# A change to a kernel

A Trainium2 kernel in raw Bass. Each change is traced through the code before it is run; then its result is given, and at the end why.

## The inputs

The reference program's inputs, by name, type and shape:

~~~text
L0_attn_hidden_states: float32 [1, 2048, 512]
L0_attn_q_w: float32 [512, 512]
L0_attn_q_b: float32 [512]
L0_attn_k_w: float32 [512, 512]
L0_attn_k_b: float32 [512]
L0_attn_v_w: float32 [512, 512]
L0_attn_v_b: float32 [512]
L0_attn_o_w: float32 [512, 512]
L0_attn_o_b: float32 [512]
L0_ffn_sw1: float32 [256, 512]
L0_ffn_swg: float32 [256, 512]
L0_ffn_sw2: float32 [512, 256]
L0_ffn_rw1: float32 [16, 256, 128]
L0_ffn_rwg: float32 [16, 256, 128]
L0_ffn_rw2: float32 [16, 128, 256]
L0_ffn_Wg: float32 [16, 512]
L0_ffn_Wdown: float32 [128, 512]
L0_ffn_Wup: float32 [512, 128]
L0_ffn_biases: float32 [16]
L1_attn_w_qkv: float32 [512, 1536]
L1_attn_w_out: float32 [512, 512]
L1_attn_q_gamma: float32 [32]
L1_attn_k_gamma: float32 [32]
L1_ffn_w_router: float32 [512]
L1_ffn_wq: float32 [512, 2048]
L1_ffn_bq: float32 [2048]
L1_ffn_wk: float32 [512, 1024]
L1_ffn_bk: float32 [1024]
L1_ffn_wv: float32 [512, 1024]
L1_ffn_bv: float32 [1024]
L1_ffn_wo: float32 [2048, 512]
L1_ffn_w_gate: float32 [512, 2048]
L1_ffn_w_up: float32 [512, 2048]
L1_ffn_w_down: float32 [2048, 512]
L1_ffn_ln1_w: float32 [512]
L1_ffn_ln2_w: float32 [512]
~~~

## The kernel

This version passes the check below. Parts that the changes do not touch are left out, as marked.

~~~python
from contextlib import ExitStack
import numpy as np
import concourse.bass as bass
from concourse import mybir
P = 128
F32 = mybir.dt.float32
F32R = mybir.dt.float32r
BF16 = mybir.dt.bfloat16
U32 = mybir.dt.uint32
I32 = mybir.dt.int32
ALU = mybir.AluOpType
ACT = mybir.ActivationFunctionType
AX = mybir.AxisListType.X
T = 2048
D = 512
NT = T // P
NC = D // P
TB = 512
NB = T // TB
BT = TB // P
BANK = 512
# ... lines 22 to 36 left out
        self.eng, self.sem, self.n = eng, sem, 0
# ... lines 38 to 42 left out
    last = None
# ... lines 44 to 47 left out
        last = pe.matmul(out, al, bh, start=False, stop=stop and end, **kw)
    return last
def mm32(pe, out, parts, start=True, stop=True, **kw):
    last = None
    for n, (a, b) in enumerate(parts):
        last = pe.matmul(out, a, b, start=start and n == 0, stop=stop and n == len(parts) - 1, **kw)
# ... lines 54 to 97 left out
    def __init__(self, G, M, tag, jobs, cols=1024, ring=2, stage=None, first=0, held=0):
        self.ring, self.first, self.held = ring, first, held
# ... lines 100 to 112 left out
    def load(self, queue, first=0, end=None):
# ... lines 114 to 136 left out
def stage_keys(nc, G, I, S, weights):
# ... lines 138 to 149 left out
    G.wt_out = G.sem("kv_wtout")
    RING = 4
# ... lines 152 to 156 left out
    with ExitStack() as stack:
# ... lines 158 to 169 left out
        def eT(b):
            return X[0:EXPERTS, b * BT, :]
        def wT(b):
            return X[0:EXPERTS, b * BT + 1, :]
# ... lines 174 to 200 left out
        def _(pe):
# ... lines 202 to 220 left out
            def values(t):
                if t >= 1:
                    pe.wait_ge(v_ready, t)
                mm3(pe, pss[V], [(x(t, c), w("v", c)) for c in range(NC)]).then_inc(v_mm, 1)
            def logits(b):
                if b >= 1:
                    pe.wait_ge(p1, b)
                pe.wait_ge(lo_ready, (b + 1) * BT)
# ... lines 229 to 231 left out
            def sums_of(t):
                pe.wait_ge(kp_ready, t + 1)
                pe.wait_ge(v_ready, t + 1)
                for g in range(NC):
                    last = pe.matmul(sum_of(g), kp[:, t % 2, g * P:(g + 1) * P], vv[:, t % 2, g, :],
                                     start=t == 0 and g in (0, NC - 1), stop=t == NT - 1, skip_group_check=True)
                last.then_inc(kv_done, 1)
# ... lines 239 to 243 left out
            for t in range(NT):
# ... lines 245 to 249 left out
                values(t)
                if t >= 1:
                    sums_of(t - 1)
# ... lines 253 to 259 left out
                if t == GATES:
                    pe.wait_ge(p1, NB)
                    for n in range(NT):
                        cols = slice((n % BT) * P, (n % BT + 1) * P)
                        last = pe.transpose(pss[SMALL][:, n * EXPERTS:(n + 1) * EXPERTS], eT(n // BT)[:, cols],
                                            G.ident[0:EXPERTS, 0:EXPERTS])
                    last.then_inc(ez_mm, 1)
                if TURNED <= t:
                    b = t - TURNED
                    if b < NB:
                        pe.wait_ge(gate_done, 1)
                        wait(pe, wt_sb, b)
                        for k in range(BT):
                            last = pe.transpose(pss[SMALL][0:EXPERTS, k * P:(k + 1) * P], gw[:, b * BT + k, :], G.ident[:, :])
                        last.then_inc(wt_mm, 1)
            sums_of(NT - 1)
# ... lines 276 to 339 left out
        def _(dve):
# ... lines 341 to 351 left out
            def scales(g):
# ... lines 353 to 355 left out
                dve.scalar_tensor_tensor(shift[:, cols], mv[:, cols, 0], -1.0, rstd[:, cols], ALU.mult, ALU.mult
# ... lines 357 to 361 left out
            def gates():
# ... lines 363 to 376 left out
                chain.done(dve.tensor_tensor(gw[:, :, :], gp[:, :, :], grep[:, :, :], ALU.mult))
                chain.done(dve.reduce_sum(gsum[:, :], gw[:, :, :], axis=AX))
                chain.done(dve.reciprocal(ginv[:, :], gsum[:, :]))
                chain.done(dve.tensor_scalar(ginv[:, :], ginv[:, :], ROUTE_SCALE, None, ALU.mult))
                dve.tensor_tensor(gz[:, :, :], gp[:, :, :], ginv[:, :].unsqueeze(2).to_broadcast([P, NT, EXPERTS]),
                                  ALU.mult).then_inc(share_ready, 1)
            def roots():
# ... lines 384 to 387 left out
                chain.done(dve.tensor_tensor(gbias[:, :, :], gbias[:, :, :], gz[:, :, :], ALU.mult))
                chain.done(dve.tensor_tensor(groot[:, :, :], groot[:, :, :], gbias[:, :, :], ALU.add))
                dve.scalar_tensor_tensor(gw[:, :, :], groot[:, :, :], 0.5, grep[:, :, :], ALU.mult, ALU.mult
# ... lines 391 to 430 left out
        G.sum_of = sum_of
# ... lines 432 to 439 left out
def stage_experts(nc, G, I, S):
# ... lines 441 to 444 left out
    sums = G.sem("ex_sums")
    U = 2 * NB
    W = 2 * HID + 2 * LAT
    RING = 4
    LATE = 3
    with ExitStack() as stack:
# ... lines 451 to 462 left out
        G.acc = acc
# ... lines 464 to 486 left out
        def _(pe):
# ... lines 488 to 496 left out
            def gates(i, k):
# ... lines 498 to 503 left out
                if isinstance(i, int) and i == 0 and k == 0:
                    pe.wait_ge(sums, 1)
# ... lines 506 to 588 left out
        def _(dve):
            for g in range(NC):
                dve.tensor_tensor(G.kvb[:, g, :], G.sum_of(g)[:, 0:P], G.headmask[:, :], ALU.mult)
            for g in range(NC):
                last = dve.tensor_tensor(G.ksb[:, g, :], G.headmask[:, 0:P:HD],
                                         G.sum_of(g)[:, P:P + 1].to_broadcast([P, P // HD]), ALU.mult)
            last.then_inc(sums, 1)
# ... lines 596 to 599 left out
            def weigh(i, k):
# ... lines 601 to 606 left out
                dve.scalar_tensor_tensor(rw[:, k % 2, :], gate[k % 2][:, :], 0.0, wb[:, par, b * TB:(b + 1) * TB],
                                         ALU.max, ALU.mult).then_inc(rw_done, 1)
            def hidden(i, k):
# ... lines 610 to 613 left out
                dve.tensor_tensor(h[:, k % RING, :], up[k % 2][:, :], tt[:, k % 2, :], ALU.mult).then_inc(h_done, 1)
# ... lines 615 to 622 left out
                        queries.low(dve, QUERIES_AT.index(k), QUERIES_AT.index(k) + 1)
            looped(dve, EXPERTS // 2, body)
def stage_attend0(nc, G, I):
    q_mm, e_done, r_done, qp_done, z_mm, zi_done, zs_mm, at_done, link, b_in = (
        G.sem("at_" + n) for n in ("q_mm", "e", "r", "qp", "z_mm", "zi", "zs_mm", "at", "link", "b_in"))
    n_done, nqb_done, sums_made, pair_done, second_done = (G.sem("at_" + n) for n in ("n", "nqb", "sums", "pair", "second"))
    turned, kv_hi, kv_lo, m_mm, m_hi, m_lo = (G.sem("at_" + n) for n in ("turned", "kv_hi", "kv_lo", "m_mm", "m_hi", "m_lo"))
    G.u_mm = G.sem("o0_u_mm")
    acc_hi, acc_lo = G.sem("at_acc_hi"), G.sem("at_acc_lo")
    with ExitStack() as stack:
        M = Memory(nc, stack, "at_")
        qh, ql = G.wqh, G.wql
        oh, ol = M.sb("oh", [P, NC * D], F32R), M.sb("ol", [P, NC * D], F32R)
# ... lines 636 to 642 stand in the diff
        kvTh, kvTl = M.sb("kvTh", [P, NC, P], F32R), M.sb("kvTl", [P, NC, P], F32R)
        pair32, pairsel = M.sb("pair32", [P, NC, P]), M.sb("pairsel", [P, NC, P], F32R)
        second4, second = M.sb("second4", [P, NC]), M.sb("second", [P, 1])
        ks64 = M.sb("ks64", [P, NC, 2 * HD])
        zi = M.sb("zi", [P, TB])
        zh, zz = M.sb("zh", [P, TB], F32R), M.sb("zz", [P, 2, TB], F32R)
        G.clear_semaphores()
        block = stack.enter_context(nc.Block())
        UN = NB * NC
        TURN = 7
        def chunk(c):
            return slice(c * D, (c + 1) * D)
        def spread_bank(n):
# ... lines 656 to 661 left out
        def _(pe):
# ... lines 663 to 673 left out
            def sums(b):
                wait(pe, zi_done, b - 1)
                if b == TURN - 6:
                    pe.wait_ge(kv_lo, 1)
                for g in range(NC):
                    n = b * NC + g
                    pe.wait_ge(qp_done, n + 1)
                    if n == 0:
                        pe.wait_ge(sums_made, 5)
                    last = pe.matmul(G.ps[6 + b % 2][(g % 2) * 2 * HD:(g % 2 + 1) * 2 * HD, :], ks64[:, g, :], G.X[:, n, :],
                                     start=g < 2, stop=g >= 2)
                last.then_inc(z_mm, 1)
# ... lines 686 to 697 left out
            def folded(g):
                if g == 0:
                    pe.wait_ge(acc_lo, NB)
                    weights.ready(pe, 0)
                    pe.wait_ge(kv_lo, 1)
                wait(pe, m_lo, g - 1)
                mm3(pe, G.ps[2 + g % 2][:, :], [((kvTh[:, g, :], kvTl[:, g, :]), (oh[:, chunk(g)], ol[:, chunk(g)]))]
                    ).then_inc(m_mm, 1)
            def spread(b, g):
                n = b * NC + g
                if b < NB - 1:
                    wait(pe, at_done, n - 1)
                elif g >= 2:
                    pe.wait_ge(at_done, n - 3)
                if n == 0:
                    pe.wait_ge(acc_lo, 2)
                    pe.wait_ge(pair_done, 4)
                if g == 0:
                    pe.wait_ge(zi_done, b + 1)
                pe.matmul(spread_bank(n), pairsel[:, g, :], zz[:, b % 2, :], start=True, stop=True).then_inc(zs_mm, 1)
            for g in range(NC):
                queries(0, g)
                if g == 1:
                    turns()
            for b in range(NB - 1):
                for g in range(NC):
                    queries(b + 1, g)
                    if b >= 1:
                        spread(b - 1, g)
                    if g == 0:
                        sums(b)
            folded(0)
            folded(1)
            spread(NB - 2, 0)
# ... lines 732 to 749 stand in the diff
                act.activation(G.acch[:, b * TB:(b + 1) * TB], G.acc[b][:, :], ACT.Copy).then_inc(acc_hi, 1)
            act.wait_ge(b_in, 16)
            act.mul(nqb[:, :], qb[:, :], -1.0).then_inc(nqb_done, 1)
            act.wait_ge(nqb_done, 1)
            def features(b):
                for g in range(NC):
                    n = b * NC + g
                    act.wait_ge(q_mm, n + 1)
                    wait(act, qp_done, n - 1)
                    act.activation(e[:, n % 2, :], G.ps[4 + n % 2][:, :], ACT.Relu, bias=nqb[:, g:g + 1],
                                   scale=-1.0).then_inc(n_done, 1)
                    act.wait_ge(n_done, n + 1)
                    act.activation(e[:, n % 2, :], e[:, n % 2, :], ACT.Exp, scale=-1.0).then_inc(e_done, 1)
# ... lines 763 to 766 left out
            for b in range(NB - 1):
                features(b + 1)
                weights.high(act, cuts[b], cuts[b + 1])
# ... lines 770 to 774 left out
        def _(pool):
# ... lines 776 to 778 left out
            sums = G.ksb[:, :, :].rearrange("p (a b) j -> p a b j", b=2)
            for a in range(2):
                for m in (0, HD // 2):
                    pool.tensor_copy(twos[:, a, :, m + 4 * a:m + 4 * a + 4], sums[:, a, :, :]).then_inc(sums_made, 1)
# ... lines 783 to 796 left out
        def _(dve):
# ... lines 798 to 807 left out
            def inverses(b):
                dve.wait_ge(z_mm, b + 1)
                wait(dve, zs_mm, (b - 1) * NC)
                chain.done(dve.tensor_scalar_add(zi[:, :], G.ps[6 + b % 2], RMS_EPS))
                chain.done(dve.reciprocal(zi[:, :], zi[:, :]))
                chain.done(dve.tensor_copy(zh[:, :], zi[:, :]))
                if b == 0:
                    dve.wait_ge(second_done, 3)
                    chain.done(dve.reduce_sum(second[:, :], second4[:, :], axis=AX))
                dve.scalar_tensor_tensor(zz[:, b % 2, :], raw(zh[:, :]), second[:, :], zi[:, :], ALU.mult, ALU.add
                                         ).then_inc(zi_done, 1)
            def weighed(b, g):
                n = b * NC + g
                dve.wait_ge(zs_mm, n + 1)
                dve.tensor_tensor(G.X[:, n, :], spread_bank(n), G.X[:, n, :], ALU.mult).then_inc(at_done, 1)
            def folded(g):
                dve.wait_ge(m_hi, g + 1)
                dve.tensor_tensor(ql[:, chunk(g)], G.ps[2 + g % 2][:, :], raw(qh[:, chunk(g)]), ALU.subtract).then_inc(m_lo, 1)
            for g in range(NC):
                feature(0, g)
            dve.wait_ge(kv_hi, 1)
            dve.tensor_tensor(kvTl[:, :, :], G.ps[TURN].rearrange("p (g n) -> p g n", g=NC), raw(kvTh[:, :, :]), ALU.subtract
# ... lines 830 to 850 stand in the diff
    names = ("r", "t", "h", "hh", "hl", "ath", "atl", "o_mm", "x1")
    r_done, t_done, h_done, hh_done, hl_done, ath_done, atl_done, o_mm, x1_done = (G.sem("o0_" + n) for n in names)
    u_mm = G.u_mm
    x_in = [G.sem(f"o0_x_in{n}") for n in range(2)]
    xb_done, b_in, q_mm, kh_done, kl_done = (G.sem("o0_" + n) for n in ("xb", "b_in", "q_mm", "kh", "kl"))
    k_in = [G.sem(f"o0_k_in{c}") for c in range(NC)]
    kp_high, kp_low = G.sem("o0_kp_high"), G.sem("o0_kp_low")
    POOLED = 2
    var_ready, sd_ready, rstd_ready, xn_ready, xt_ready, hi_ready, lo_ready, res_ready, link = (
        G.sem("b_" + n) for n in ("var", "sd", "rstd", "xn", "xt", "hi", "lo", "res", "link"))
    wr_in, sc_done, r_stored, plus_ready = (G.sem("b_" + n) for n in ("wr_in", "sc", "r_stored", "plus"))
    RING = 4
    xn_stored = [G.sem(f"b_xn_stored{n}") for n in range(RING)]
    with ExitStack() as stack:
# ... lines 865 to 881 left out
        xn, wr, weighed = M.sb("xn", [P, RING, D]), M.sb("wr", [P, D]), M.sb("weighed", [P, D], BF16)
# ... lines 883 to 947 left out
        def _(pool):
# ... lines 949 to 952 left out
            def table(n):
                k, m = n // 2, n % 2
                pool.wait_ge(G.tab_in, 48)
                pool.tensor_tensor(G.tab[:, k, m, :, :], cs[m][:, :, :],
                                   gam[:, k, m, :].unsqueeze(1).to_broadcast([P, NT, HD]), ALU.mult).then_inc(G.tables, 1)
# ... lines 958 to 973 left out
        def _(pe):
# ... lines 975 to 984 left out
            def output(t):
                b, k = t // BT, t % BT
# ... lines 987 to 1017 left out
            for b in range(NB):
# ... lines 1019 to 1022 left out
                for k in range(BT):
                    t = b * BT + k
# ... lines 1025 to 1032 left out
        def _(act):
# ... lines 1034 to 1039 left out
            def highs(n):
                b, half = n // 2, n % 2
                act.wait_ge(h_done, n + 1)
                wait(act, o_mm, (b - 1) * BT)
# ... lines 1044 to 1059 left out
            def residual(t):
                act.wait_ge(xn_ready, t + 1)
                act.wait_ge(plus_ready, t + 1)
                act.activation(G.X[:, t, :], G.X[:, t, :], ACT.Identity, bias=shift[:, t % 2:t % 2 + 1],
                               scale=plus[:, t % 2:t % 2 + 1]).then_inc(res_ready, 1)
# ... lines 1065 to 1082 left out
            for t in range(NT):
                b, k = t // BT, t % BT
# ... lines 1085 to 1097 left out
                residual(t)
# ... lines 1099 to 1102 left out
        def _(dve):
            chain = Chain(dve, link)
            def gated(n):
                dve.wait_ge(t_done, n + 1)
                dve.wait_ge(u_mm, 2 * n + 2)
                dve.tensor_tensor(r[n % 2], G.ps[gate_bank(n) + 1][:, :], r[n % 2], ALU.mult).then_inc(h_done, 1)
# ... lines 1109 to 1118 left out
            def total(t):
                dve.wait_ge(o_mm, t + 1)
                dve.wait_ge(xb_done, t + 1)
                dve.wait_ge(atl_done, (t // BT + 1) * NC)
# ... lines 1123 to 1129 left out
            def scales(t):
# ... lines 1131 to 1134 left out
                dve.scalar_tensor_tensor(shift[:, s], mv[:, 0:1], -1.0, rstd[:, s], ALU.mult, ALU.mult
# ... lines 1136 to 1147 left out
            def score(t):
# ... lines 1149 to 1152 left out
                dve.scalar_tensor_tensor(weighed[:, :], xn[:, t % RING, :], 1.0, wr[:, :], ALU.mult, ALU.mult,
# ... lines 1154 to 1164 left out
            for t in range(NT):
                b, k = t // BT, t % BT
# ... lines 1167 to 1187 left out
def stage_qkv(nc, G, I, S):
# ... lines 1189 to 1194 left out
    G.qk_out, G.v_out = qk_out, v_out
    with ExitStack() as stack:
# ... lines 1197 to 1218 left out
        G.last_heads, G.last_values = store_heads, last_values
# ... lines 1220 to 1222 left out
        def _(sp):
# ... lines 1224 to 1236 left out
            for t in range(NT):
# ... lines 1238 to 1243 left out
                if t == BT:
# ... lines 1245 to 1250 left out
                if t % BT == 1 and t > BT:
                    first_pair(t // BT - 1)
# ... lines 1253 to 1255 left out
        def _(pe):
# ... lines 1257 to 1279 left out
            def values(t):
                wait(pe, v_sb, t - 1)
                if t == 0:
                    for c in range(NC):
                        pe.wait_ge(vwl_done, c + 1)
                        last = mm3(pe, G.ps[4], [(x(0, c), (w["v"][0][:, c * D:(c + 1) * D], w["v"][1][:, c * D:(c + 1) * D]))],
                                   start=c == 0, stop=c == NC - 1)
                    last.then_inc(v_mm, 1)
                else:
                    product(t, "v", 4 + t % 2).then_inc(v_mm, 1)
# ... lines 1290 to 1292 left out
            values(0)
# ... lines 1294 to 1296 left out
            values(1)
            transposes(1)
            for t in range(3, NT):
# ... lines 1300 to 1302 left out
                if t >= 4:
                    values(t - 2)
            values(NT - 2)
            transposes(NT - 1)
            values(NT - 1)
# ... lines 1308 to 1368 left out
        def _(pool):
            pool.memset(vs[:, :, :, HD:2 * HD], 1.0).then_inc(ones_done, 1)
            for t in range(NT):
                pool.wait_ge(rs_done, t + 1)
                for k in range(2):
                    pool.wait_ge(sum_done, 2 * t + k + 1)
                    wait(pool, yt_mm, 2 * (t - 1) + k + 1)
                    pool.tensor_tensor(y[:, k, :].rearrange("p (h d) -> p h d", h=H0),
                                       t2[:, k, :].rearrange("p (h d) -> p h d", h=H0),
                                       rs[:, t % 2, k, :].unsqueeze(2).to_broadcast([P, H0, HD]), ALU.mult).then_inc(y_done, 1)
# ... lines 1379 to 1384 left out
        def _(dve):
# ... lines 1386 to 1391 left out
            def means(t):
# ... lines 1393 to 1395 left out
                dve.tensor_scalar(ms[:, :, :], ms[:, :, :], 1.0 / HD, RMS_EPS, ALU.mult, ALU.add).then_inc(ms_done, 1)
            def inverses(t):
                dve.wait_ge(sd_done, t + 1)
                wait(dve, y_done, 2 * (t - 1))
                dve.reciprocal(rs[:, t % 2, :, :], sd[:, :, :]).then_inc(rs_done, 1)
            def turned(t, k):
# ... lines 1402 to 1406 left out
                dve.tensor_tensor(t1[:, k, :].rearrange("p (h d) -> p h d", h=H0), q4,
                                  tab[:, k, 0, t, :].unsqueeze(1).to_broadcast([P, H0, HD]), ALU.mult)
                for m in range(2):
                    sin = tab[:, k, 1, t, m * half:(m + 1) * half].unsqueeze(1).to_broadcast([P, H0, half])
                    last = dve.tensor_tensor(r4[:, :, m * half:(m + 1) * half],
                                             q4[:, :, (1 - m) * half:(2 - m) * half], sin, ALU.mult)
# ... lines 1413 to 1426 left out
            inverses(0)
            turned(0, 1)
            for t in range(1, NT):
# ... lines 1430 to 1432 left out
                inverses(t)
                low(t - 1)
            low(NT - 1)
class Plan:
    def __init__(self, b):
        back = WINDOW // P
        q0, q1 = b * BT, (b + 1) * BT
# ... lines 1440 to 1442 left out
        for qt in range(q0, q1):
            first = max(0, qt - back)
            count = qt - first + 1
            pieces = max(-(-count // BT), 2 if count == BT else 1)
            cuts = [first + count * k // pieces for k in range(pieces + 1)]
            self.maxima.append((qt, list(zip(cuts, cuts[1:]))))
        self.chunks = 2 * sum(len(c) for _, c in self.maxima)
        self.back = back
def sums_of(dram, b0, b1):
    n = (b1 - b0) * H0 * TB // P
    return dram[b0:b1].rearrange("b h t -> (b h t)").rearrange("(p n) -> p n", n=n)
def spread_inverses(queue, S, b, z, sem):
    for j in range(P // HD):
        queue.dma_start(z[j * HD:(j + 1) * HD, :, :],
                        S.rden[b].rearrange("(g j) t -> j g t", j=P // HD)[j].partition_broadcast(HD)).then_inc(sem, 16)
def stage_attend1(nc, G, I, S):
    K3 = 3 * HD
    KM = K3 + 2
    plans = [Plan(b) for b in range(NB)]
    PAIRS = H0 // 2
    keys_before = [sum(len(p.keys) for p in plans[:b]) for b in range(NB)]
    KEYS = sum(len(p.keys) for p in plans)
    chunks_before = [sum(p.chunks for p in plans[:b]) for b in range(NB)]
    CHUNKS = sum(p.chunks for p in plans)
    scale = 1.0 / float(np.sqrt(HD))
    s_mm, p_done, av_mm, a_mm, a_red, m_done, mr_mm, mr_sb, o_sb, kones, link = (G.sem("l1_" + n) for n in (
        "s_mm", "p", "av_mm", "a_mm", "a_red", "m", "mr_mm", "mr_sb", "o_sb", "kones", "link"))
    q_in, k_in, v_in = ([G.sem(f"l1_{n}{k}") for k in range(2)] for n in ("q_in", "k_in", "v_in"))
# ... lines 1471 to 1476 stand in the diff
    nm_done, mh_done, cut_done = G.sem("l1_nm"), G.sem("l1_mh"), G.sem("l1_cut")
    sr_in, iota_done, se_link, sel_done, pos_mm, oh_done, pick_mm = (G.sem("se_" + n) for n in (
# ... lines 1479 to 1485 stand in the diff
        edges, cutoff, carry = M.sb("edges", [P, BANK + P]), G.stage, M.sb("carry", [P, 4, 1])
        mx, nm = M.sb("mx", [P, 2, BT, 3]), M.sb("nm", [P, 2, BT])
        mrow = M.sb("mrow", [P, BT, 2 * HD], F32R)
        M.sb("aligned", [P, 4])
        q, k = [G.q0, M.sb("q", [P, 2, T], F32R)], [G.k0, M.sb("k", [P, 2, T], F32R)]
        v0_at = nc.sbuf_base
        v = [M.sb(f"v{par}", [P, NT, 2, 2 * HD]) for par in range(2)]
        wraw = nc.alloc_sbuf_tensor_at("l1_wraw", [P, NC, D], F32, offset=v0_at)
        pt = nc.alloc_sbuf_tensor_at("l1_pt", [P, PR, 2, TB], F32, offset=G.qw_at)
        ob = M.sb("ob", [P, 2, TB])
        dn, dn2 = M.sb("dn", [P, 2 * H0 * TB // P]), M.sb("dn2", [P, H0 * TB // P])
        sr, junk, same = G.out_o1[:, :, :].rearrange("p g n -> p (g n)"), M.sb("junk", [P, 2, T], BF16), M.sb("same", [P, 2, P])
        count, rank_of, sel = M.sb("count", [P, NT, 6]), M.sb("rank", [P, NT]), M.sb("sel", [P, NT], BF16)
        place, numi, ordi = M.sb("place", [P, NT]), M.sb("numi", [P, NT], I32), M.sb("ordi", [P, SEL], I32)
        order, before = M.sb("order", [P, SEL]), M.sb("before", [P, P])
# ... lines 1501 to 1511 left out
        def _(sp):
# ... lines 1513 to 1524 left out
            def store(queue, unit_no, pair, b):
                queue.wait_ge(o_sb, unit_no + 1)
                for h in range(2):
                    rows = slice(h * 2 * HD, h * 2 * HD + HD)
                    queue.dma_start(S.o[bass.ds(pair * 2 * HD + h * HD, HD), b * TB:(b + 1) * TB], ob[rows, b % 2, :]
                                 ).then_inc(o_out[b % 2], 16)
                    one = slice(h * 2 * HD + HD, h * 2 * HD + HD + 1)
                    queue.dma_start(S.den[b, bass.ds(pair * 2 + h, 1), :], ob[one, b % 2, :]
                                 ).then_inc(o_out[b % 2], 16)
# ... lines 1534 to 1547 left out
            def body(i, first, last):
                for u in range(2 * NB):
                    par, b, _, _, no = unit(i, u)
                    if last and u == NB + 1:
                        sp.wait_ge(o_out[0], 64 * (PAIRS * NB // 2 - 1))
                        sp.wait_ge(av_mm, (PAIRS - 1) * KEYS)
                        sp.dma_start(G.out_o[:, :, :], S.o[:, 0:TB].rearrange("(g p) t -> p g t", p=P)).then_inc(out_o_in, 16)
                    if last and u == NB + 2:
                        sp.wait_ge(o_out[1], 64 * (PAIRS * NB // 2 - 1))
                        sp.dma_start(dn[:, :], sums_of(S.den, 0, 2)).then_inc(den_in, 16)
                        sp.wait_ge(rden, 1)
                        sp.dma_start(sums_of(S.rden, 0, 2), dn[:, :]).then_inc(rden_out, 16)
                        sp.wait_ge(rden_out, 16)
                        spread_inverses(sp, S, 0, G.out_z, z_in)
                        sp.wait_ge(sel_done, 1)
                        sp.dma_start(G.out_o1[:, :, :], S.o[:, TB:2 * TB].rearrange("(g p) t -> p g t", p=P)).then_inc(out_o1_in, 16)
                    if last and u == NB + 3:
                        sp.wait_ge(o_out[0], 64 * (PAIRS * NB // 2))
# ... lines 1566 to 1571 stand in the diff
                        store(sp, no, i * 2 + par, b)
                    if last and u == NB - 1:
                        sp.wait_ge(av_mm, (PAIRS - 1) * KEYS)
                        sp.dma_start(wraw[:, :, :], I["w_out"].rearrange("(c p) n -> p c n", p=P)).then_inc(w_in, 16)
                    if b == NB - 1 and not last:
                        load(i * 2 + 2 + par, par, False)
            looped(sp, PAIRS // 2, body)
            G.o_out = [(o_out[n], 64 * PAIRS * NB // 2) for n in range(2)]
            sp.wait_ge(out_o_in, 16)
            sp.wait_ge(out_o1_in, 16)
            sp.wait_ge(rden2_out, 16)
        assert KEYS % 2 == 0
        def position(u, j):
            return (u // NB) * KEYS + keys_before[u % NB] + j
# ... lines 1586 to 1599 left out
        for u in range(2 * NB):
            chunks = [(u, "chunk", h, m, c, k0, k1) for h in range(2)
                      for m, (qt, cuts) in enumerate(plans[u % NB].maxima) for c, (k0, k1) in enumerate(cuts)]
# ... lines 1603 to 1631 left out
        def _(pe):
            def maximum(i, n):
# ... lines 1634 to 1639 left out
                if kind == "chunk":
# ... lines 1641 to 1648 left out
                    qt = b * BT + m
# ... lines 1650 to 1652 left out
                else:
                    pe.wait_ge(m_done, no + 1)
                    for m in range(BT):
# ... lines 1656 to 1674 left out
            def places():
                pe.wait_ge(sel_done, 1)
                pe.wait_ge(a_red, PAIRS * CHUNKS)
                pe.wait_ge(mr_sb, PAIRS * NB * 2)
                pe.matmul(G.ps[6][:, 0:NT], G.strict[:, :], sel[:, :], start=True, stop=False, skip_group_check=True)
                for t in range(NT - 1):
                    last = pe.matmul(G.ps[6][:, t + 1:NT], onesb[:, :], sel[:, t:t + 1].to_broadcast([P, NT - 1 - t]),
                                     start=False, stop=t == NT - 2, skip_group_check=True)
                last.then_inc(pos_mm, 1)
# ... lines 1684 to 1690 left out
            def values(i, u, j):
                par, b, keys, _, no = unit(i, u)
                kt, qa, qz = plans[b].keys[j]
                n = keys + j
                if cut(b, j) is None:
                    pe.wait_ge(p_done, n + 1)
                else:
                    pe.wait_ge(cut_done, cuts_upto(i, u, j))
                if j == 0:
                    wait(pe, o_sb, no)
                    if b == 0:
                        pe.wait_ge(v_in[par], (i + 1) * 16)
                bank = G.ps[4]
                for h in range(2):
                    last = pe.matmul(bank[h * 2 * HD:(h + 1) * 2 * HD, (qa - b * BT) * P:(qz + 1 - b * BT) * P],
                                     v[par][:, kt, h, :], pt[:, step_part(b, j), h, 0:(qz - qa + 1) * P],
                                     start=j == 0, stop=j == len(plans[b].keys) - 1)
                last.then_inc(av_mm, 1)
# ... lines 1709 to 1712 left out
            def body(i, first, last):
                for u in range(2 * NB):
# ... lines 1715 to 1717 left out
                    for j in range(0, steps, 2):
# ... lines 1719 to 1722 left out
                        if end and j == PLACES:
                            places()
                        if end and j == PICKS:
# ... lines 1726 to 1733 left out
                        values(i, u, j)
                        values(i, u, j + 1)
            looped(pe, PAIRS // 2, body)
        @block.gpsimd
        def _(pool):
# ... lines 1739 to 1748 left out
            def masked(i, u, j):
# ... lines 1750 to 1755 left out
                pool.tensor_tensor(turn[:, :], before[:, 0:2], before[:, 0:2], ALU.mult)
# ... lines 1757 to 1769 left out
        def _(act):
# ... lines 1771 to 1783 left out
            def output(i, u):
                par, b, keys, _, no = unit(i, u)
                act.wait_ge(av_mm, keys + len(plans[b].keys))
                if i_at_least(i, u, 2):
                    act.wait_ge(o_out[b % 2], (i * 4 + (u // 2)) * 64)
# ... lines 1789 to 1801 left out
            def body(i, first, last):
                for u in range(2 * NB):
                    for j in range(0, len(plans[u % NB].keys), 2):
# ... lines 1805 to 1812 left out
                        if last and u == 2 * NB - 1 and j in (6, 8):
                            for g in range(j - 6, j - 4):
                                act.wait_ge(on, g + 1)
# ... lines 1816 to 1826 left out
        def _(dve):
# ... lines 1828 to 1833 left out
            def reduce(i, n):
# ... lines 1835 to 1838 left out
                qt = b * BT + m
# ... lines 1840 to 1864 left out
            def segments(t):
                cuts = sorted({*range(0, T + 1, BANK), t * P})
                return list(zip(cuts, cuts[1:]))
            def rank(t, n):
                own, pieces = G.score[:, t:t + 1], segments(t)
                if t == 0 and n == 0:
                    dve.memset(count[:, :, :], 0.0)
# ... lines 1872 to 1877 left out
                if n < len(pieces):
                    k0, k1 = pieces[n]
                    dve.tensor_scalar(junk[:, t % 2, k0:k1], sr[:, k0:k1], own, 0.0, ALU.is_ge if k1 <= t * P else ALU.is_gt,
                                      ALU.add, accum_out=count[:, t, n:n + 1])
                    return
                tokens.done(dve.scalar_tensor_tensor(same[:, t % 2, :], sr[:, t * P:(t + 1) * P], own, before[:, :],
                                                     ALU.is_equal, ALU.mult, accum_out=count[:, t, n:n + 1]))
                if t == NT - 1:
                    tokens.done(dve.reduce_sum(rank_of[:, :], count[:, :, :], axis=AX))
# ... lines 1887 to 1893 left out
            def places():
                dve.wait_ge(pos_mm, 1)
                tokens.done(dve.scalar_tensor_tensor(place[:, :], G.ps[6][:, 0:NT], 1.0, sel[:, :], ALU.add, ALU.mult))
            def onehots(tiles):
                for t in tiles:
                    dve.tensor_scalar(onehot[:, t, :], order[:, :], place[:, t:t + 1], None, ALU.is_equal
                                      ).then_inc(oh_done, 1)
            def chosen():
                dve.wait_ge(pick_mm, 1)
                tokens.done(dve.tensor_copy(picked[:, :, :], G.ps[7][:, 0:2 * NS].rearrange("p (m n) -> p m n", n=2)))
                tokens.done(dve.scalar_tensor_tensor(G.idx[:, :], picked[:, :, 0], float(P), picked[:, :, 1],
                                                     ALU.mult, ALU.add))
            for at in due(0, -1, False):
                if at[1] == MB:
                    chain.done(dve.tensor_copy(mrow[:, :, :].rearrange("p m n -> p (m n)"), edges[:, P:P + BT * 2 * HD]))
                reduce(*at)
            def body(i, first, last):
                for u in range(2 * NB):
                    for j in range(len(plans[u % NB].keys)):
                        for at in due(i, position(u, j), last) if j % 2 else ():
                            reduce(*at)
                        if first:
                            ranked(position(u, j), range(0, NT // 2), 8, 2 * KEYS - 8)
                        if last:
                            ranked(position(u, j), range(NT // 2, NT), 2, 2 * KEYS - 16)
                        if last and u == 2 * NB - 2 and j % 2 == 0 and j // 2 < NC:
                            c = j // 2
                            part = slice(c * D, (c + 1) * D)
                            dve.wait_ge(w_hi, c // 2 + 1)
                            dve.tensor_tensor(G.out_wl[:, part], wraw[:, c, :], raw(G.out_wh[:, part]), ALU.subtract
                                              ).then_inc(w_lo, 1)
                    if last and u == 2 * NB - 2:
# ... lines 1926 to 1945 stand in the diff
    ROWS = 4
    def __init__(self, G, M):
        self.xs = M.sb("xs", [P, NS, D])
        self.cs = [M.sb("routed_cos", [P, NS, HDF]), M.sb("routed_sin", [P, NS, HDF])]
        self.hn = M.sb("hn", [P, NS, D])
        self.hT_at = G.nc.sbuf_base
        self.hT = M.sb("hT", [P, NC, SEL])
        self.rows_at = G.nc.sbuf_base
        self.rows = M.sb("rows", [P, self.ROWS, D])
        self.bias_at = G.nc.sbuf_base
        self.bias = M.sb("bias", [P, (NHQ + 2 * NHK) * HDF])
        self.ring, self.ring32 = G.ring, G.ring32
        self.ln, self.sc = M.sb("ln", [P, 2, NC]), M.sb("sc", [P, NS])
# ... lines 1959 to 1966 left out
    def normalise(self, dve, chain, x, k):
        dve.tensor_tensor(self.hn[:, :, :], x, x, ALU.mult).then_inc(self.sq_done, 1)
        dve.wait_ge(self.sq_done, k + 1)
        chain.done(dve.reduce_sum(self.ms[:, :], self.hn[:, :, :], axis=AX))
        dve.tensor_scalar(self.ms[:, :], self.ms[:, :], 1.0 / D, RMS_EPS, ALU.mult, ALU.add).then_inc(self.ms_done, 1)
        dve.wait_ge(self.sd_done, k + 1)
        chain.done(dve.reciprocal(self.rs[:, :], self.sd[:, :]))
        for m in range(NS):
            dve.tensor_scalar(self.hn[:, m, :], x[:, m, :], self.rs[:, m:m + 1], None, ALU.mult).then_inc(self.hn_done, 1)
# ... lines 1976 to 1978 left out
    def transposed(self, pe, G, k):
        for m in range(NS):
            pe.wait_ge(self.hn_done, k * NS + m + 1)
            for c in range(NC):
                last = pe.transpose(G.ps[6 + m][:, c * P:(c + 1) * P], self.hn[:, m, c * P:(c + 1) * P], G.ident[:, :])
            last.then_inc(self.hT_mm, 1)
    def weigh(self, dve, G, k):
        dve.wait_ge(self.ln_in, 32)
        for m in range(NS):
            dve.wait_ge(self.hT_mm, k * NS + m + 1)
            dve.tensor_tensor(self.hT[:, :, m * P:(m + 1) * P], G.ps[6 + m].rearrange("p (c n) -> p c n", c=NC),
                              self.ln[:, k, :].unsqueeze(2).to_broadcast([P, NC, P]), ALU.mult).then_inc(self.hT_done, 1)
def stage_output1(nc, G, I, S, R, out):
# ... lines 1992 to 1998 stand in the diff
    with ExitStack() as stack:
        M = Memory(nc, stack, "o1_")
        dn = M.sb("dn", [P, H0 * TB // P])
        o_at = nc.sbuf_base
        o = [None, G.out_o1] + [M.sb(f"o{b}", [P, NC, TB]) for b in range(2, NB)]
        z = M.sb("z", [P, 2, NC, TB])
        half = NC * TB * 4
        oh = [G.out_oh] + [nc.alloc_sbuf_tensor_at(f"o1_oh{b}", [P, NC, TB], F32R, offset=G.qw_at + (b % 2) * half)
                           for b in range(1, NB)]
        ol = [G.out_ol, nc.alloc_sbuf_tensor_at("o1_ol1", [P, NC, TB], F32R, offset=G.out_o1_at)]
        ol += [nc.alloc_sbuf_tensor_at(f"o1_ol{b}", [P, NC, TB], F32R, offset=o_at + (b - 2) * half)
               for b in range(2, NB)]
        r = R.rows
        block = stack.enter_context(nc.Block())
        @block.sync
        def _(sp):
# ... lines 2015 to 2048 stand in the diff
        def _(pool):
            for m in range(NS):
                where = bass.IndirectOffsetOnAxis(G.idx[:, m:m + 1], 0)
                pool.indirect_dma_start(R.xs[:, m, :], None, S.xn, where).then_inc(gath, 16)
# ... lines 2053 to 2058 stand in the diff
            G.last_outputs(act)
            def high(b, g):
                act.wait_ge(on, (b - 1) * NC + g + 1)
                if b >= 3:
                    act.wait_ge(o_mm, (b - 1) * BT)
                act.activation(oh[b][:, g, :], o[b][:, g, :], ACT.Copy).then_inc(ohi, 1)
            for t in range(NT):
                b, k = t // BT, t % BT
                if b + 1 < NB:
                    high(b + 1, k)
                elif k == 0:
                    R.root(act, 0)
                act.wait_ge(res, t + 1)
                act.dma_start(out[t * P:(t + 1) * P, :], r[:, t % R.ROWS, :]).then_inc(stored[t % R.ROWS], 16)
        @block.vector
        def _(dve):
            chain = Chain(dve, link)
            def normal(b, g):
# ... lines 2077 to 2084 stand in the diff
            for t in range(NT):
                b, k = t // BT, t % BT
                if t == BT - 1:
                    dve.wait_ge(den_in, 16)
                    dve.reciprocal(dn[:, :], dn[:, :]).then_inc(rden, 1)
                if b + 1 < NB:
                    normal(b + 1, k)
                elif k == 0:
                    dve.wait_ge(gath, 16 * 4 * NS)
                    R.normalise(dve, chain, R.xs[:, :, :], 0)
                elif k == BT - 1:
                    R.weigh(dve, G, 0)
                dve.wait_ge(o_mm, t + 1)
                dve.wait_ge(r_in[t % R.ROWS], 16 * (t // R.ROWS + 1))
                dve.tensor_tensor(r[:, t % R.ROWS, :], G.ps[t % BANKS], r[:, t % R.ROWS, :], ALU.add).then_inc(res, 1)
# ... lines 2100 to 2102 left out
        def _(pe):
            for t in range(NT):
                b, k = t // BT, t % BT
# ... lines 2106 to 2117 left out
    cut = lambda a, n: WA[:, NC * a:NC * (a + n)].rearrange("p (c n) -> p c n", c=NC)
# ... lines 2119 to 2126 left out
def stage_routed(nc, G, I, R, out):
# ... lines 2128 to 2148 left out
    with ExitStack() as stack:
# ... lines 2150 to 2222 left out
        def _(pool):
# ... lines 2224 to 2243 left out
            for k in range(R.ROWS):
                pool.wait_ge(R.out_stored[k], 16 * NT // R.ROWS)
# ... lines 2246 to 2263 left out
        def _(pe):
# ... lines 2265 to 2270 left out
            def values(n):
                u, m = vunits[n]
                rows = slice(m * P, (m + 1) * P)
                wait(pe, v_done, n - 1)
                if n == 0:
                    pe.wait_ge(hTl_done, NS)
                for c in range(NC):
                    if m == 0:
                        pe.wait_ge(vwl_done, u * NC + c + 1)
                    _, hi, low = value_piece(u * NC + c)
                    last = mm3(pe, G.ps[4 + n % 2], [((hTh[:, c, rows], hTl[:, c, rows]), (hi, low))], start=c == 0, stop=c == NC - 1)
                last.then_inc(v_mm, 1)
# ... lines 2283 to 2288 left out
            for n in range(NH):
                if n == VALUES_AT:
                    for i in range(len(vunits)):
                        values(i)
# ... lines 2293 to 2307 left out
            def spread(h):
                pe.wait_ge(pn_done, h + 1)
                wait(pe, pt_done, h - 1)
                for j in range(3):
                    last = pe.transpose(G.ps[2 + h % 2][:, j * P:(j + 1) * P], pr[:, h % 3, j * P:(j + 1) * P], G.ident[:, :])
                last.then_inc(pt_mm, 1)
# ... lines 2314 to 2324 left out
            for h in range(NHQ):
                if h + 2 < NHQ:
                    scores(h + 2)
                spread(h)
# ... lines 2329 to 2388 left out
        def _(act):
# ... lines 2390 to 2400 left out
            for p in range(2 * NC):
                if p == NC:
                    for k in range(R.ROWS):
                        act.wait_ge(R.out_stored[k], 16 * NT // R.ROWS)
# ... lines 2405 to 2420 left out
            def spread(h):
                act.wait_ge(pt_mm, h + 1)
                wait(act, av_mm, h - 1)
                act.activation(pt[:, h % 2, :], G.ps[2 + h % 2][:, 0:3 * P], ACT.Copy).then_inc(pt_done, 1)
# ... lines 2425 to 2432 left out
            for h in range(NHQ):
                spread(h)
# ... lines 2435 to 2496 left out
        def _(dve):
            chain = Chain(dve, link)
            def turned(n):
# ... lines 2500 to 2503 left out
                dve.scalar_tensor_tensor(t1[:, n % 3, :], part, R.hb[:, n:n + 1], cosT[:, :], ALU.add, ALU.mult)
                for k in range(2):
                    rows = slice((1 - k) * P // 2, (2 - k) * P // 2)
                    last = dve.scalar_tensor_tensor(dst[k * P // 2:(k + 1) * P // 2, :], part[rows, :], R.hb[rows, n:n + 1],
                                                    sinT[rows, :], ALU.add, ALU.mult)
# ... lines 2509 to 2529 left out
            def maxima(h):
# ... lines 2531 to 2537 left out
                dve.tensor_scalar(nm[:, h % 3, :], nm[:, h % 3, :], scale, None, ALU.mult).then_inc(nm_done, NS)
            def normalised(h):
                dve.wait_ge(p_done, NS * (h + 1))
                chain.done(dve.reciprocal(rsum[:, h % 3, :], ssum[:, h % 3, :]))
                for m in range(NS):
                    cols = slice(m * P, (2 * m + 1) * P)
                    last = dve.tensor_scalar(pr[:, h % 3, cols], pr[:, h % 3, cols], rsum[:, h % 3, m:m + 1], None, ALU.mult)
# ... lines 2545 to 2548 left out
            def gate_up_low(fb, n):
                whole, hi, low, ln = gu_piece(fb, n)
                dve.wait_ge(guh_done, fb * 2 * NC + n + 1)
                dve.scalar_tensor_tensor(low, whole, ln, raw(hi), ALU.mult, ALU.subtract).then_inc(gul_done, 1)
# ... lines 2553 to 2572 left out
            dve.tensor_scalar(R.ms[:, :], R.ms[:, :], 1.0 / D, RMS_EPS, ALU.mult, ALU.add).then_inc(R.ms_done, 1)
# ... lines 2574 to 2576 left out
            def product(j):
                m = j % NS
                dve.wait_ge(sig_done, j + 1)
                dve.scalar_tensor_tensor(sig[:, j % 2, :], G.ps[2 * (j % 3)], R.rs[:, m:m + 1], sig[:, j % 2, :], ALU.mult, ALU.mult
# ... lines 2581 to 2584 left out
                dve.scalar_tensor_tensor(mt[:, j % 2, :], G.ps[2 * (j % 3) + 1], R.rs[:, m:m + 1], sig[:, j % 2, :], ALU.mult, ALU.mult
# ... lines 2586 to 2606 left out
            for m in range(NS):
                dve.wait_ge(dn_mm, m + 1)
                chain.done(dve.tensor_tensor(hn[:, m, :], G.ps[4 + m], x1[:, m, :], ALU.add))
                dve.tensor_scalar(hn[:, m, :], hn[:, m, :], gate[:, m:m + 1], None, ALU.mult).then_inc(delta_done, 1)
class Scratch:
    def __init__(self, nc):
# ... lines 2613 to 2620 left out
        self.den = dram("layer1_sums", [NB, H0, TB])
        self.score = dram("layer1_scores", [T])
        self.rden = dram("layer1_inverse_sums", [NB, H0, TB])
# ... lines 2624 to 2639 left out
    def sem(self, name):
        self.sems.append(self.nc.alloc_semaphore(name=name))
        return self.sems[-1]
# ... lines 2643 to 2649 left out
def program(nc, I, out):
    S = Scratch(nc)
    with ExitStack() as stack:
        G = Globals(nc, stack)
# ... lines 2654 to 2705 left out
        with ExitStack() as routed:
# ... lines 2707 to 2715 left out
            G.out_z = nc.alloc_sbuf_tensor_at("out_z", [P, NC, TB], F32, offset=k0_at + half)
# ... lines 2717 to 2769 left out
def kernel(**inputs):
# ... lines 2771 to 2775 left out
    dram = {name: nc.dram_tensor(name + "_in", a.shape, mybir.dt.from_np(a.dtype), kind="ExternalInput").ap()
# ... lines 2777 to 2782 left out
~~~

## The check

Each version is built for the chip and then run in the instruction-level simulator with its race detector on. The run must end, and the outputs must be finite and agree with the reference within bounds. A version can fail by a data race, a semaphore race, a deadlock, NaN or inf, wrong values, a read of memory that it has not written, or a refusal by the build. The simulator fills memory that was never written with NaN and refuses most reads of bytes that still belong to an earlier tile.

## Change 1, to the kernel above

~~~diff
--- before.py
+++ after.py
@@ -636,7 +636,7 @@
         weights = SplitWeights(G, M, "o0s_", [
             (h[:, :], l[:, :], I[n + "T"].rearrange("(c p) n -> p c n", p=P))
             for n, (h, l) in (("o", (oh, ol)), ("sw1", G.sw["sw1"]), ("swg", G.sw["swg"]))], cols=D, ring=NC, stage=G.stage)
-        cuts = [0, 3, 6, 8]
+        cuts = [0, 4, 8, 8]
         assert cuts[-1] == len(weights.pieces)
         qb, nqb = M.sb("qb", [P, NC]), M.sb("nqb", [P, NC])
         e, r = M.sb("e", [P, 2, TB]), M.sb("r", [P, 2, TB])
@@ -732,18 +732,16 @@
             spread(NB - 2, 1)
             weights.ready(pe, 2)
             shared_part(0, "swg")
-            sums(NB - 1)
+            folded(2)
+            folded(3)
             spread(NB - 2, 2)
             spread(NB - 2, 3)
-            folded(2)
-            folded(3)
+            sums(NB - 1)
             shared_part(0, "sw1")
             shared_part(1, "swg")
-            spread(NB - 1, 0)
-            spread(NB - 1, 1)
+            for g in range(NC):
+                spread(NB - 1, g)
             shared_part(1, "sw1")
-            spread(NB - 1, 2)
-            spread(NB - 1, 3)
         @block.scalar
         def _(act):
             for b in range(NB):
@@ -830,21 +828,23 @@
                               ).then_inc(kv_lo, 1)
             for b in range(NB - 1):
                 for g in range(NC):
+                    if b == NB - 2 and g == NC - 1:
+                        weighed(b - 1, g)
                     feature(b + 1, g)
-                    if b >= 1:
+                    if b >= 1 and not (b == NB - 2 and g == NC - 1):
                         weighed(b - 1, g)
                     if g == 0:
                         inverses(b)
                 weights.low(dve, cuts[b], cuts[b + 1])
+            folded(0)
+            folded(1)
             weighed(NB - 2, 0)
             weighed(NB - 2, 1)
-            folded(0)
-            folded(1)
-            inverses(NB - 1)
             folded(2)
             folded(3)
             weighed(NB - 2, 2)
             weighed(NB - 2, 3)
+            inverses(NB - 1)
             for g in range(NC):
                 weighed(NB - 1, g)
 def stage_output0(nc, G, I, S):
@@ -1471,6 +1471,7 @@
     o_out = [G.sem(f"l1_o_out{k}") for k in range(2)]
     den_in, rden, rden_out, z_in, out_o_in, out_o1_in = (
         G.sem("l1_" + n) for n in ("den_in", "rden", "rden_out", "z_in", "out_o_in", "out_o1_in"))
+    G.z1_in = G.sem("l1_z1_in")
     den2_in, rden2, rden2_out = (G.sem("l1_" + n) for n in ("den2_in", "rden2", "rden2_out"))
     w_in, w_hi, w_lo, on, ohi = (G.sem("l1_" + n) for n in ("w_in", "w_hi", "w_lo", "on", "ohi"))
     first_in, far_ones = G.sem("l1_first_in"), G.sem("l1_far_ones")
@@ -1479,7 +1480,7 @@
         "sr_in", "iota", "link", "sel", "pos_mm", "oh", "pick_mm"))
     PR = 4
     LEAD = 37
-    PLACES, PICKS = 4, 10
+    PLACES, PICKS = 0, 8
     MB = 3
     with ExitStack() as stack:
         M = Memory(nc, stack, "l1_")
@@ -1566,6 +1567,8 @@
                         sp.dma_start(dn2[:, :], sums_of(S.den, 2, 3)).then_inc(den2_in, 16)
                         sp.wait_ge(rden2, 1)
                         sp.dma_start(sums_of(S.rden, 2, 3), dn2[:, :]).then_inc(rden2_out, 16)
+                        sp.wait_ge(on, NC)
+                        spread_inverses(sp, S, 1, G.out_z, G.z1_in)
                     if last and u == 2 * NB - 1:
                         G.last_outputs = lambda queue, no=no, pair=i * 2 + par, b=b: store(queue, no, pair, b)
                     else:
@@ -1926,20 +1929,17 @@
                         dve.wait_ge(den_in, 16)
                         dve.reciprocal(dn[:, :], dn[:, :]).then_inc(rden, 1)
                     if last and u == 2 * NB - 1:
+                        places()
+                        onehots(range(NT))
                         dve.wait_ge(z_in, 64)
                         dve.wait_ge(out_o_in, 16)
                         for g in range(NC):
                             dve.tensor_tensor(G.out_o[:, g, :], G.out_z[:, g, :], G.out_o[:, g, :], ALU.mult).then_inc(on, 1)
-                        places()
-                        onehots(range(NT // 4))
                         dve.wait_ge(den2_in, 16)
                         dve.reciprocal(dn2[:, :], dn2[:, :]).then_inc(rden2, 1)
-                        onehots(range(NT // 4, NT // 2))
                         for g in range(NC):
                             dve.wait_ge(ohi, g + 1)
                             dve.tensor_tensor(G.out_ol[:, g, :], G.out_o[:, g, :], raw(G.out_oh[:, g, :]), ALU.subtract)
-                            if g % 2 == 1:
-                                onehots(range((g + 3) * NT // 8, (g + 5) * NT // 8))
                         chosen()
             looped(dve, PAIRS // 2, body)
 class Routed:
@@ -1992,7 +1992,8 @@
     ohi, olo, on, o_mm, res, link = (G.sem("o1_" + n) for n in ("hi", "lo", "on", "mm", "res", "link"))
     den_in, rden, rden_out, gath = (G.sem("o1_" + n) for n in ("den_in", "rden", "rden_out", "gath"))
     r_in, stored = ([G.sem(f"o1_{n}{k}") for k in range(R.ROWS)] for n in ("r_in", "stored"))
-    o_in, z_in = ([G.sem(f"o1_{n}{b}") for b in range(1, NB)] for n in ("o_in", "z_in"))
+    o_in = [G.sem(f"o1_o_in{b}") for b in range(1, NB)]
+    z_in = [None, G.z1_in, G.sem("o1_z_in2"), G.sem("o1_z_in3")]
     R.out_stored = stored
     wh, wl = G.out_wh, G.out_wl
     BANKS = 6
@@ -2015,34 +2016,20 @@
             def values(b):
                 cols = slice(b * TB, (b + 1) * TB)
                 sp.dma_start(o[b][:, :, :], S.o[:, cols].rearrange("(g p) t -> p g t", p=P)).then_inc(o_in[b - 1], 16)
-            def inverses(b):
-                if b == 3:
-                    sp.wait_ge(on, NC)
-                spread_inverses(sp, S, b, z[:, b % 2, :, :], z_in[b - 1])
             def residual(t):
                 if t >= R.ROWS:
                     sp.wait_ge(stored[t % R.ROWS], 16 * (t // R.ROWS))
                 sp.dma_start(r[:, t % R.ROWS, :], S.r[t * P:(t + 1) * P, :]).then_inc(r_in[t % R.ROWS], 16)
-            inverses(1)
-            residual(0)
-            residual(1)
+            for t in range(R.ROWS):
+                residual(t)
             values(2)
             for sem, count in G.o_out:
                 sp.wait_ge(sem, count)
-            sp.dma_start(dn[:, :], sums_of(S.den, NB - 1, NB)).then_inc(den_in, 16)
-            residual(2)
-            residual(3)
-            inverses(2)
+            spread_inverses(sp, S, 2, z[:, 0, :, :], z_in[2])
+            values(3)
             sp.dma_start(R.ln[:, 0, :], I["ln1_w"]).then_inc(R.ln_in, 16)
             sp.dma_start(R.ln[:, 1, :], I["ln2_w"]).then_inc(R.ln_in, 16)
-            sp.wait_ge(rden, 1)
-            sp.dma_start(sums_of(S.rden, NB - 1, NB), dn[:, :]).then_inc(rden_out, 16)
-            for t in range(BT, BT + 2):
-                residual(t)
-            values(3)
-            sp.wait_ge(rden_out, 16)
-            inverses(3)
-            for t in range(BT + 2, NT):
+            for t in range(BT, NT):
                 residual(t)
             R.load_biases(sp, I)
         @block.gpsimd
@@ -2053,6 +2040,13 @@
                 for n, name in enumerate(("cos128", "sin128")):
                     pool.indirect_dma_start(R.cs[n][:, m, :], None, I[name], where).then_inc(gath, 16)
                 pool.indirect_dma_start(R.sc[:, m:m + 1], None, S.score.unsqueeze(1), where).then_inc(gath, 16)
+            for sem, count in G.o_out:
+                pool.wait_ge(sem, count)
+            pool.dma_start(dn[:, :], sums_of(S.den, NB - 1, NB)).then_inc(den_in, 16)
+            pool.wait_ge(rden, 1)
+            pool.dma_start(sums_of(S.rden, NB - 1, NB), dn[:, :]).then_inc(rden_out, 16)
+            pool.wait_ge(rden_out, 16)
+            spread_inverses(pool, S, 3, z[:, 1, :, :], z_in[3])
             pool.wait_ge(gath, 16 * 4 * NS)
         @block.scalar
         def _(act):
@@ -2077,8 +2071,9 @@
                 if g == 0:
                     if b >= 2:
                         dve.wait_ge(o_in[b - 1], 16)
-                    dve.wait_ge(z_in[b - 1], 64)
-                dve.tensor_tensor(o[b][:, g, :], z[:, b % 2, g, :], o[b][:, g, :], ALU.mult).then_inc(on, 1)
+                    dve.wait_ge(z_in[b], 64)
+                inverse = G.out_z if b == 1 else z[:, b % 2, :, :]
+                dve.tensor_tensor(o[b][:, g, :], inverse[:, g, :], o[b][:, g, :], ALU.mult).then_inc(on, 1)
             def low(b, g):
                 dve.wait_ge(ohi, (b - 1) * NC + g + 1)
                 dve.tensor_tensor(ol[b][:, g, :], o[b][:, g, :], raw(oh[b][:, g, :]), ALU.subtract).then_inc(olo, 1)
~~~

### Trace

1. Hunks in order.
   - attend0: `cuts` becomes [0,4,8,8].
   - attend0 PE tail: `folded(2)`, `folded(3)` move up, `sums(3)` goes after `spread(2,3)`, and the four `spread(3,g)` stand together before `shared_part(1,"sw1")`.
   - attend0 DVE: `weighed(1,3)` goes before `feature(3,3)`. `folded(0)`, `folded(1)` come before `weighed(2,0)`. `inverses(3)` comes after `weighed(2,3)`.
   - attend1: new semaphore `G.z1_in`; PLACES and PICKS become 0 and 8.
   - attend1 SP: waits `on` >= NC and loads the block 1 inverses into `G.out_z`.
   - attend1 DVE: `places()` and all `onehots` come first.
   - output1: `z_in` is reindexed, `inverses` is removed, SP is reordered, the `dn` chain and z slot 1 move to the Pool queue, and `normal(1,g)` reads `G.out_z`.

2. `cuts`. The slices are 0..3, 4..7 and none. ACT `weights.high` and DVE `weights.low` use the same list, so both handle four pieces per trip. With ring=NC=4, piece 4 reuses slot 0 after piece 0's low, in trip 0. ACT reaches 4..7 after `features(2)`, and DVE passes its 0..3 lows at the end of b=0. Neither needs a later trip of the other. The final value 8 keeps the assert. The load code is left out.

3. Does DVE `weighed(1,3)` before `feature(3,3)` close a cycle? It waits zs_mm >= 8, from `spread(1,3)`, which PE issues after `queries(3,3)`. That query uses bank 5, last used by n=13, whose feature (3,1) is earlier on DVE. `spread(1,3)` (n=7) waits at_done >= 6, met by `weighed(1,1)`. ACT `features` for n=15 waits qp_done >= 14, again `feature(3,1)`. No cycle appears in printed lines; the waits inside `queries` are left out.

4. PE tail against DVE tail.
   - PE `folded(0)` and `folded(1)` need no m_lo. DVE `folded(0)`, `folded(1)` then raise m_lo to 2.
   - `spread(2,0)` (n=8) waits at_done >= 7 and zi_done >= 3. `inverses(2)` ran in the loop, so both come.
   - `spread(2,1)` waits at_done >= 8, met by `weighed(1,3)`.
   - PE `folded(2)` waits m_lo >= 1 and `folded(3)` waits m_lo >= 2. Both are met before DVE needs their products.
   - `spread(2,2)` waits at_done >= 9 and `spread(2,3)` waits 10, from `weighed(2,0)` and `weighed(2,1)`.
   - `sums(3)` writes bank 7 after zi_done >= 2, so `inverses(1)` has read it. DVE `inverses(3)` waits z_mm >= 4 and zs_mm >= 8. PE has issued everything these need.

5. Could `spread(3,0)` and `spread(3,1)`, which have no at_done wait, overwrite an unread bank? `spread(3,0)` waits zi_done >= 4. That increment now follows `weighed(2,3)` on DVE, whose queue is strict FIFO, and `inverses(3)` is the reader of bank 7. The ordering is stronger than in the old program. zz slot 1 was last read by `spread(1,*)`, covered by zs_mm >= 8. `spread(3,2)` and `spread(3,3)` keep at_done >= 11 and 12. The bank map and `shared_part` are left out; `shared_part(1,"swg")` stays behind `folded(3)`.

6. PLACES=0: can PE stall for ever at the last unit? `places()` waits sel_done, a_red >= PAIRS*CHUNKS and mr_sb >= PAIRS*NB*2. The last unit's scores presumably take the negated maxima through q's extra rows (KM = K3+2), so its maxima would be issued before `values` at u=7, j=0. The due schedule is left out, so this is not fully shown. SP already waits sel_done at u=NB+2=6, and DVE ranking ends at about 2*KEYS-16. Bank 6 is free after a_red and mr_sb.

7. New chain at u=7. PE j=0 gives pos_mm. DVE `places()` and 16 onehots follow, then z_in 64 and out_o_in, then `on` 1..4. ACT at j=6 needs `on` 1 and 2, and at j=8 needs 3 and 4. PE reaches j=0 with earlier ACT work only. Picks at j=8 need onehots that DVE finishes before `on`, so ACT's wait cannot starve them. Then den2_in, rden2, ohi 1..4 and pick_mm for `chosen()` all arrive. `place` is guarded by `tokens.done`. z_in comes from SP at u=6, where rden has already been raised. No cycle.

8. SP refill of `out_z`. `on` >= NC=4 is raised by the four DVE products that read `out_z`, so the overwrite is ordered. S.rden[1] was stored by `sums_of(S.rden,0,2)`, and `rden_out` >= 16 was waited for. SP first waits rden2, which follows `on` on DVE and needs only the issued den2 DMA. Four DMAs of 16 give 64 on `z1_in`, dedicated to this transfer. stage_output1 prints no semaphore clear between its tiles and the Block, so the count survives as `G.o_out` does. Does another tile overlie k0_at+half in output1? `oh[1]` and `oh[3]` lie at qw_at+half, where attend1's `pt` lived beside live keys, so that region is distinct. Other placements are left out.

9. output1 SP. Residuals 0..3 fill four rows with r_in 16 each. The loop from BT=4 waits stored >= 16*(t//4), with no tile skipped or repeated. Residuals 2 and 3 now precede the `G.o_out` waits. The transfer in flight is the last store from `ob`, issued by ACT. Do row slots 2 and 3 overlap `ob`? Slots 0 and 1 were already unguarded. Where Routed sits relative to attend1's memory is left out. If both start at one base, rows lie within the first few tens of KiB, where q and k are, while `ob` follows q, k and both v. No printed line gives an overlap.

10. z and dn. z[:,0] gets block 2 after both o_out waits, from S.rden[2], whose `rden2_out` attend1 awaited. z[:,1] gets block 3 on Pool. The removed `on` >= NC wait protected block 1's use of that slot, and block 1 now reads `out_z`, so nothing there needs protection. Pool waits o_out before reading S.den[3] and writing dn, then rden, then rden_out >= 16 before spreading. Waiting full completion is what the Trainium skill's DMA page requires of a dependent DMA. `values(3)` also follows the o_out waits.

11. Can Pool and DVE block each other? DVE waits den_in at t=3, before its gath wait at t=12. Pool issues the gathers without waiting, then the dn load needs only ACT's last stores, issued at ACT's start. DVE raises rden at t=3; block 3's inverses are needed at t=8. `z_in[b]` with [None, z1, z2, z3] matches `spread_inverses` targets z_in[2] and z_in[3], while `o_in[b-1]` is unchanged. These are fp32 copies between DRAM and SBUF, legal on the Pool queue.

12. Weighing. No printed line yields a cycle, missing wait or misindexed semaphore. The riskiest new access is the block 1 refill of `G.out_z` in attend1, read in output1. It is closed by `sp.wait_ge(on, NC)` and `dve.wait_ge(z_in[b], 64)`. Residual doubt rests on unseen aliases (`out_z`, row slots 2 and 3) and on the maxima schedule at PLACES=0. The forecast is a pass.

Verdict before the run: it passes the check (chance of passing: 77 in 100).

### Result

The version passed the check. It also gave the right result on a Trainium2 chip.

## Why change 1 passed

A near version failed with a data race:

~~~text
RaceCondition: Single-core race (core 0)
WRITE(o1_z) without proper synchronization with prior op READ(l1_ob) that updates l1_o_out1 to 976, but this WRITE only waited on l1_o_out1 >= 960 since its last clear or decrement (4 increments before that are not counted). Both are SDMA packets (numbered per (queue, engine) ring, over the whole run, in the order their producers registered them): prior is packets on HWDGE queue of Activation (qActDynamicHW) engines 0,1,2,3,4,5,6,7,8,9,10,11,12,13,14,15 (#4 on engine 0); current is packets on HWDGE queue of SP (qSPDynamicHW) engines 0,1,2,3,4,5,6,7,8,9,10,11,12,13,14,15 (#425 on engine 0): dif [cut]
[cut]
~~~

From that version to this one:

~~~diff
--- before.py
+++ after.py
@@ -2021,10 +2021,10 @@
                     sp.wait_ge(stored[t % R.ROWS], 16 * (t // R.ROWS))
                 sp.dma_start(r[:, t % R.ROWS, :], S.r[t * P:(t + 1) * P, :]).then_inc(r_in[t % R.ROWS], 16)
-            residual(0)
-            residual(1)
+            for t in range(R.ROWS):
+                residual(t)
             values(2)
+            for sem, count in G.o_out:
+                sp.wait_ge(sem, count)
             spread_inverses(sp, S, 2, z[:, 0, :, :], z_in[2])
-            residual(2)
-            residual(3)
             values(3)
             sp.dma_start(R.ln[:, 0, :], I["ln1_w"]).then_inc(R.ln_in, 16)
~~~

The place that could most easily have broken is the write of block 2's inverses, `spread_inverses(sp, S, 2, z[:, 0, :, :], z_in[2])`. The message shows that output1's `z` shares bytes with attend1's `ob`. The last store from `ob` is issued on the Activation queue by `G.last_outputs(act)`, while this write goes out on SP.

In attend1 SP waits for `o_out[1]` only up to 64*(8*4/2 - 1) = 960. The last store's four DMAs of 16 take it to 1024, and 976 is the first of them. The near version wrote `z` on the 960 wait alone, hence the race.

This version places `for sem, count in G.o_out: sp.wait_ge(sem, count)` before the write, with count 64*PAIRS*NB // 2 = 1024. The kernel before the change also had that loop ahead of `inverses(2)`. The Pool queue repeats both waits before loading `dn` and filling `z[:, 1, :, :]`.

The deciding rule comes from the message, and the Trainium skill's DMA page agrees: only the full semaphore count shows that a DMA is finished, and DMAs on different queues, such as Activation's and SP's here, are otherwise unordered. Residuals 2 and 3 also moved ahead of the waits; the simulator found no race there. The near version on a chip: not run.

The trace in hindsight. The forecast was right. Step 10 decided it, noting that `z[:,0]` "gets block 2 after both o_out waits", and that Pool waits for them too. It tied these waits to `S.den` and `dn`, not to the `ob` bytes under `z`. Step 9 tested `ob` only against the row slots, and step 12 ranked the `out_z` refill as riskiest, so the real hazard was closed but not named. Steps 2, 3, 5, 6, 8 and 9 leaned on left-out lines: the piece loads, the waits in `queries`, the bank map, the due schedule and the placements. The pass settles the maxima schedule at PLACES=0 and the aliases of `out_z` and row slots 2 and 3 for the simulator; the chip run gave the right result as well.

To carry over. When DMAs that fill a new stage's tiles are reordered or moved to another queue, check that each one overlying the previous stage's store buffer still follows a wait for the full count of that buffer's last store, not the count one store earlier.
